# A change to a kernel

A Trainium2 kernel in raw Bass. Each change is traced through the code before it is run; then its result is given, and at the end why.

## The inputs

From the reference program:

~~~python
kernel_name = 'mk_flamingo_gated_d1_seqx_r4_268c7f'
~~~

The reference program's inputs, by name, type and shape:

~~~text
x: float32 [32, 128, 512]
ctx_2048: float32 [32, 128, 512]
g_xattn: float32 [1]
g_ffn: float32 [1]
L0_xattn_q_w: float32 [512, 512]
L0_xattn_q_b: float32 [512]
L0_xattn_k_w: float32 [512, 512]
L0_xattn_k_b: float32 [512]
L0_xattn_v_w: float32 [512, 512]
L0_xattn_v_b: float32 [512]
L0_xattn_k_img_w: float32 [512, 512]
L0_xattn_k_img_b: float32 [512]
L0_xattn_v_img_w: float32 [512, 512]
L0_xattn_v_img_b: float32 [512]
L0_xattn_o_w: float32 [512, 512]
L0_xattn_o_b: float32 [512]
L0_xattn_norm_q_w: float32 [512]
L0_xattn_norm_k_w: float32 [512]
L0_xattn_norm_k_img_w: float32 [512]
L0_ffn_gate_w: float32 [512, 8]
L0_ffn_up_w: float32 [512, 2048]
L0_ffn_down_w: float32 [2048, 512]
L0_ffn_expert_weight: float32 [512, 512]
L0_ffn_ln_gamma: float32 [512]
L0_ffn_ln_beta: float32 [512]
~~~

## The kernel

This version passes the check below. Parts that the changes do not touch are left out, as marked.

~~~python
from contextlib import ExitStack
import concourse.bass as bass
from concourse import mybir
F32 = mybir.dt.float32
F32R = mybir.dt.float32r
ALU = mybir.AluOpType
ACT = mybir.ActivationFunctionType
AX = mybir.AxisListType
P = 128
D = 512
KT = D // P
NH = 16
HD = D // NH
HG = P // HD
NG = NH // HG
EPS_LN = 1e-5
EPS_RMS = 1e-6
DMA = 16
def flamingo_layer(nc, t, out):
    NB = t["x"].shape[0]
    GB = D // P
# ... lines 22 to 25 left out
    def at_least(eng, sem, value, apart=False):
        if isinstance(value, int) and value <= 0:
            return
        eng.wait_ge(sem, value)
        if apart and not isinstance(value, int):
            eng.sem_inc(passed[eng], 1)
    with ExitStack() as whole:
        def sem(name):
            return whole.enter_context(nc.semaphore(name))
        def sb(ctx, name, shape, dt=F32):
            return ctx.enter_context(nc.sbuf_tensor(name, shape, dt))
        wide = whole.enter_context(nc.psum_tensor("wide", [P, NG, D], F32))
        bank = [wide[:, n, :] for n in range(NG)]
        bank += [whole.enter_context(nc.psum_tensor(f"bank{n}", [P, D], F32))[:, :] for n in range(NG, 8)]
        ident = sb(whole, "ident", [P, P])
        gains = sb(whole, "gains", [P, 2])
        tanh_g = sb(whole, "tanh_g", [P, 2])
        powers = sb(whole, "powers", [P, 1])
        s_ident, ld_v = sem("ident_loaded"), sem("bv_and_gains_loaded")
        passed = {e: sem(f"passed_{n}") for n, e in enumerate((nc.sync, nc.tensor, nc.vector, nc.gpsimd))}
        s_tanh = sem("tanh_done")
        s_pow = sem("powers_set")
        def mm3(eng, dst, stat, mov, first=True, last=True, ready=None):
            n = len(stat)
            for k, ((ah, al), (bh, bl)) in enumerate(zip(stat, mov)):
                if ready:
                    ready(k)
                eng.matmul(dst, ah, bh, start=first and k == 0, stop=False)
                eng.matmul(dst, ah, bl, start=False, stop=False)
                mm = eng.matmul(dst, al, bh, start=False, stop=last and k == n - 1)
            return mm
        WN = ("wk", "wq", "wv", "wo")
        W = {n: (sb(whole, n + "_hi", [P, KT, D], F32R), sb(whole, n + "_lo", [P, KT, D], F32R)) for n in WN}
# ... lines 59 to 64 left out
        ff = feed_forward_start(nc, whole, t, x2_dram, bank, ident, tanh_g, powers, W, fx, fy, pair, eight, ring_dram, at_least, mm3)
        block = whole.enter_context(nc.Block())
        with ExitStack() as ctx:
            bk, bq = (pair[:, n, :] for n in range(2))
# ... lines 69 to 72 left out
            junk_k, junk_q = sb(ctx, "junk_k", [P, D]), sb(ctx, "junk_q", [P, D])
# ... lines 74 to 79 left out
            tgbo = sb(ctx, "tgbo", [P, D])
# ... lines 81 to 97 left out
            ld_bk, ld_bq, ld_bo, ld_n = (sem("ld_" + n) for n in ("bk", "bq", "bo", "norms"))
# ... lines 99 to 102 left out
            wh, wl, wl_late, cst = sem("weights_hi"), sem("weights_lo"), sem("late_weights_lo"), sem("row_consts")
# ... lines 104 to 107 left out
            ac_sq, ac_xT, ac_pT, ac_aT, ac_kqT, ac_qf, ac_c, ac_e = (
# ... lines 109 to 111 left out
            BV, BO, BK, BQ, BTX = (bank[n] for n in (4, 5, 6, 7, 7))
# ... lines 113 to 115 left out
            BO_NEXT, BO_LAST = bank[4], bank[3]
            t_first = [sb(ctx, f"tsum{n}", [P, D]) for n in range(4)]
# ... lines 118 to 121 left out
            def is_slot(b, n):
                return isinstance(b, int) and b == n
# ... lines 124 to 151 left out
            def probs_taken(eng, a, g):
                late = a - (NB - 2) if isinstance(a, int) else -1
                if late < 0:
                    at_least(eng, ac_pT, a * NG + (g + 1))
                elif g % 2:
                    at_least(eng, dv_p, 2 * late + g // 2 + 1)
                else:
                    at_least(eng, ac_pT, (NB - 2) * NG + 2 * late + g // 2 + 1)
# ... lines 160 to 172 left out
            def row(eng, dst, src, s):
                eng.dma_start(dst[:, :], t[src].broadcast_to([P, D])).then_inc(s, DMA)
            def cols(a, k):
# ... lines 176 to 184 left out
            def part(n, i, k):
# ... lines 186 to 188 left out
            def _(sp):
                def weight(n):
                    w = t[WN[n]].rearrange("p (k n) -> p k n", k=KT)
                    for k in range(2):
                        half = slice(k * KT // 2, (k + 1) * KT // 2)
                        sp.dma_start(w_stage[n][:, half, :], w[:, half, :]).then_inc(ld_w[n][k], DMA)
                def load(b, par, src, dst, s):
                    sp.dma_start(dst[par][:, :], src[b]).then_inc(s[par], DMA)
# ... lines 197 to 206 stand in the diff
                    row(sp, bv, "bv", ld_v)
                    for n in range(2):
                        sp.dma_start(gains[:, n:n + 1], t[("g_xattn", "g_ffn")[n]].broadcast_to([P, 1])).then_inc(ld_v, DMA)
                    sp.wait_ge(wl, 2 * KT)
                    weight(3)
                    sp.wait_ge(cst, 1)
                    row(sp, tgbo, "bo", ld_bo)
                    sp.wait_ge(dv_xn, 1)
                    load(2, 0, t["x"], xin, ld_x)
                    sp.wait_ge(ac_c, 1)
                    sp.wait_ge(po_c, 1)
                    load(2, 0, t["ctxT"], cin, ld_c)
                def slot(s, par):
# ... lines 220 to 246 left out
                    if has(s + 4):
                        at_least(sp, ac_c, s + 3, apart=True)
                        at_least(sp, po_c, s + 3, apart=True)
                        load(s + 4, par, t["ctxT"], cin, ld_c)
                    if kq_dealt(n):
                        at_least(sp, st_qd, dealt_count(n), apart=True)
                        at_least(sp, dv_qT, n - XD, apart=True)
# ... lines 254 to 259 stand in the diff
                        for m in range(2):
                            sp.wait_ge(st_x2[m], GB // 2 * DMA)
# ... lines 262 to 282 left out
            def _(pe):
# ... lines 284 to 286 left out
                def split_weight(b, n):
                    if not is_slot(b, 0):
                        return None
                    if n < 2:
                        return lambda k: pe.wait_ge(wl, n * KT + k + 1)
                    return lambda k: pe.wait_ge(wl_late, k + 1) if k < KT // 2 else pe.wait_ge(wl, 2 * KT + k - KT // 2 + 1)
                def turn(src, dst, s):
                    for k in range(KT):
                        mm = pe.transpose(cols(dst, k), cols(src, k), ident[:, :])
                    mm.then_inc(s, 1)
# ... lines 297 to 311 left out
                def project_out(o, dst):
                    if is_slot(o, 0):
                        pe.wait_ge(wl, 2 * KT + KT // 2 + KT)
                    at_least(pe, dv_aT, o + 1)
                    mm3(pe, dst, [(aT_hi[:, g, :], aT_lo[:, g, :]) for g in range(NG)], wo).then_inc(pe_O, 1)
# ... lines 317 to 321 left out
                def values(a, par):
                    at_least(pe, dv_vb, a + 1)
                    for g in range(NG):
                        probs_taken(pe, a, g)
                        dst = cols(bpv(a), g)
                        for h in range(HG):
                            mm = pe.matmul(dst[strip(h), :], cols(vb[par], g)[:, strip(h)], cols(pT[:, g, :], h), start=True, stop=True)
                    mm.then_inc(pe_PV, 1)
                def keep_clock(dst, count, width):
# ... lines 331 to 340 stand in the diff
                        scores(s)
                    at_least(pe, po_c, n + 1)
                    if has(s):
                        pe.wait_ge(ac_kqT, direct_count(s, "k"))
                    mm3(pe, BK, cT[1 - par], wk, ready=split_weight(n, 0)).then_inc(pe_K, 1)
                    at_least(pe, dv_xT, n + 1)
                    mm3(pe, BQ, xT, wq, ready=split_weight(n, 1)).then_inc(pe_Q, 1)
                    if has(s):
                        pe.wait_ge(dv_vb, 1)
                        mm3(pe, BV, cT[1 - par], wv).then_inc(pe_V, 1)
# ... lines 351 to 362 left out
                    if not has(s):
                        mm3(pe, BV, cT[1 - par], wv, ready=split_weight(n, 2)).then_inc(pe_V, 1)
                        turn_x(1)
                def slot(s, par):
# ... lines 367 to 373 left out
                    mm3(pe, BK, cT[1 - par], wk).then_inc(pe_K, 1)
# ... lines 375 to 377 left out
                    mm3(pe, BQ, xT, wq).then_inc(pe_Q, 1)
# ... lines 379 to 395 left out
                    mm3(pe, BV, cT[1 - par], wv).then_inc(pe_V, 1)
# ... lines 397 to 401 left out
                def drain(s, a, o):
# ... lines 403 to 408 left out
                    probs_taken(pe, a, 0)
                    ff.turn(pe, 0, t_first)
                    pe.wait_ge(dv_x2, o + 1)
                    turn_probs(a, a % 2, 3)
                    probs_taken(pe, a, 1)
                    ff.turn(pe, 1, t_first)
# ... lines 415 to 435 stand in the diff
            @block.vector
            def _(dve):
                def sub(dst, a, hi):
                    return dve.tensor_tensor(dst, a, hi.bitcast(F32), ALU.subtract)
                def stats(b, par):
                    at_least(dve, ld_x[par], parity_count(b, par))
                    dve.bn_stats(st6[:, :], xin[par][:, :]).then_inc(dv_bs, 1)
                    at_least(dve, po_var, b)
                    at_least(dve, dv_bs, b + 1, apart=True)
                    dve.bn_aggr(mv[:, :], st6[:, :]).then_inc(dv_st, 1)
                def add_bk(n):
                    at_least(dve, pe_K, n + 1)
                    dve.tensor_tensor(as_strips(kb[:, :]), as_strips(BK), by_strip(bk[:, :]), ALU.add).then_inc(dv_kb, 1)
                def add_bq(n):
                    at_least(dve, pe_Q, n + 1)
                    at_least(dve, ac_qf, n)
                    dve.tensor_tensor(as_strips(qb[:, :]), as_strips(BQ), by_strip(bq[:, :]), ALU.add).then_inc(dv_qb, 1)
                def scale_k(n):
# ... lines 454 to 456 left out
                    dve.scalar_tensor_tensor(out=kf[:, :], in0=kb[:, :], scalar=rk[:, 0:1], in1=nqk[:, :],
                                             op0=ALU.mult, op1=ALU.mult).then_inc(dv_kf, 1)
                def normalise(b, par):
# ... lines 460 to 463 left out
                    dve.tensor_scalar(xn[:, :], xin[par][:, :], mv[:, 0:1], rstd[:, 0:1], ALU.subtract, ALU.mult).then_inc(dv_xn, 1)
                def lo_xT(b):
                    at_least(dve, ac_xT, b + 1)
                    if dealt(b):
                        sub(xnT_lo[:, :], x_turned[:, :], xnT_hi[:, :]).then_inc(dv_xT, 1)
                    else:
                        sub(xnT_lo[:, :], BTX, xnT_hi[:, :]).then_inc(dv_xT, 1)
# ... lines 471 to 484 left out
                def maxima(b, g):
                    at_least(dve, pe_S, b + 1)
                    at_least(dve, ac_e, b * NG + (g + 1) - NG)
                    dve.tensor_reduce(nmx[:, g * HG:(g + 1) * HG], bank[g].rearrange("p (h k) -> p h k", h=HG),
                                      AX.X, ALU.max, negate=True).then_inc(dv_mx, 1)
                def inverse(b, g):
                    at_least(dve, ac_e, b * NG + (g + 1))
                    at_least(dve, po_p, b * NG + (g + 1) - NG)
                    hs = slice(g * HG, (g + 1) * HG)
                    dve.reciprocal(rr[:, hs], rs[:, hs]).then_inc(dv_rr, 1)
                def weight_lo(n, k):
                    dve.wait_ge(wh, n * KT + k + 1)
                    sub(part(n, 1, k), staged(n, k), part(n, 0, k)).then_inc(wl, 1)
                def residual_sum(o, par, src):
                    at_least(dve, po_r, o + 1)
                    if has(o - 2):
                        at_least(dve, st_x2[par], parity_count(o - 2, par))
                    at_least(dve, pe_O, o + 1)
                    dve.scalar_tensor_tensor(out=x2[par][:, :], in0=src, scalar=tanh_g[:, 0:1],
                                             in1=xres[par][:, :], op0=ALU.mult, op1=ALU.add).then_inc(dv_x2, 1)
                def split_values(a):
                    at_least(dve, ac_aT, a + 1)
                    at_least(dve, pe_O, a)
                    sub(aT_lo[:, :, :], bpv(a).rearrange("p (g q) -> p g q", g=NG), aT_hi[:, :, :]).then_inc(dv_aT, 1)
                def bias_v(s, par):
                    at_least(dve, pe_V, s + 1)
                    at_least(dve, pe_PV, s - 1)
                    dve.tensor_tensor(vb[par][:, :], BV, bv[:, :], ALU.add).then_inc(dv_vb, 1)
                def before():
                    stats(0, 0)
                    normalise(0, 0)
                    weight_lo(0, 0)
                def take_probs(a, g):
                    at_least(dve, pe_TP, a * NG + (g + 1))
                    dve.tensor_scalar(pT[:, g, :], btp(a, g), 0.0, None, ALU.add).then_inc(dv_p, 1)
                def opening(s, par):
                    n = s + 1
                    starting = not has(s)
# ... lines 523 to 532 stand in the diff
                        add_bk(n)
                        dve.wait_ge(ld_n, 2 * DMA)
# ... lines 535 to 543 stand in the diff
                        stats(2, 0)
                        return
                    for g in range(NG):
                        maxima(s, g)
                    inverse(s, 0)
                    add_bk(n)
                    inverse(s, 1)
                    inverse(s, 2)
                    add_bq(n)
                    scale_k(n)
                    inverse(s, 3)
# ... lines 555 to 565 stand in the diff
                    a, n, o = s - 1, s + 1, s - 2
                    lo_xT(n)
                    if has(o):
                        residual_sum(o, par, BO)
                        inverse(a, 3)
                    add_bk(n)
                    if has(n + 1):
# ... lines 573 to 580 stand in the diff
                        ff.stats(dve, 0, ff_tile(s))
                    if is_slot(s, NB - 2):
                        for m in range(3):
                            ff.up_lo(dve, 0, m)
                    maxima(s, 0)
                    maxima(s, 1)
                    maxima(s, 2)
# ... lines 588 to 597 left out
                def drain(s, a, o):
                    inverse(a, 3)
                    residual_sum(o, o % 2, BO)
                    take_probs(a, 1)
                    maxima(s, 0)
# ... lines 603 to 621 stand in the diff
                    ff.lo_T(dve, 0, 7)
                    ff.sum_2(dve, 0, 0)
# ... lines 624 to 631 stand in the diff
                run(dve, slot, before, drain)
            @block.scalar
            def _(act):
# ... lines 635 to 644 left out
                def hi_ctx(b, par):
                    at_least(act, ld_c[par], parity_count(b, par))
                    at_least(act, pe_V, b - 1)
                    copy(cT_hi[par][:, :], cin[par][:, :]).then_inc(ac_c, 1)
                def take_probs(a, g):
                    at_least(act, pe_TP, a * NG + (g + 1))
                    copy(pT[:, g, :], btp(a, g)).then_inc(ac_pT, 1)
                def exps(b, par, g):
                    at_least(act, dv_mx, b * NG + (g + 1))
                    at_least(act, dv_rr, b * NG + (g + 1) - NG)
                    for h in range(HG):
                        n = g * HG + h
                        i = act.activation(prob[par][:, g, h * P:(h + 1) * P], cols(bank[g], h), ACT.Exp,
                                           bias=nmx[:, n:n + 1], scale=1.0, accum_out=rs[:, n:n + 1])
                    i.then_inc(ac_e, 1)
                def weight_hi(n, k):
# ... lines 661 to 675 stand in the diff
                    at_least(act, dv_kb, n + 1)
                    at_least(act, po_ms, 2 * n - 1)
                    act.activation(junk_k[:, :], kb[:, :], ACT.Square, accum_out=ssk[:, :]).then_inc(ac_sq, 1)
                def square_q(n):
                    at_least(act, dv_qb, n + 1)
                    at_least(act, po_ms, 2 * n)
                    act.activation(junk_q[:, :], qb[:, :], ACT.Square, accum_out=ssq[:, :]).then_inc(ac_sq, 1)
# ... lines 683 to 698 left out
                def hi_aT(a):
                    at_least(act, pe_PV, a + 1)
                    at_least(act, pe_O, a)
                    copy(aT_hi[:, :, :], bpv(a).rearrange("p (g q) -> p g q", g=NG)).then_inc(ac_aT, 1)
                def opening(s, par):
                    n = s + 1
                    if not has(s):
                        square_k(0)
                        act.wait_ge(cst, 1)
# ... lines 708 to 715 left out
                        hi_ctx(1, 1)
# ... lines 717 to 719 left out
                    act.activation(tanh_g[:, :], gains[:, :], ACT.Tanh).then_inc(s_tanh, 1)
                    exps(s, par, 0)
# ... lines 722 to 732 stand in the diff
                        weight_hi(3, k)
                def slot(s, par):
# ... lines 735 to 737 left out
                    if is_slot(s, 1):
                        act.wait_ge(wl, KT)
# ... lines 740 to 792 left out
            def _(pool):
                def power(r, m, got, count, s):
                    at_least(pool, got, count)
                    pool.tensor_tensor(r[:, :], m[:, :], powers[:, 0:1], ALU.pow).then_inc(s, 1)
                def inv_rms(i, ss, m, r, scale):
                    at_least(pool, ac_sq, i, apart=True)
                    pool.tensor_scalar(m[:, :], ss[:, :], scale / D, scale * EPS_RMS, ALU.mult, ALU.add).then_inc(po_ms, 1)
                    power(r, m, po_ms, i, po_ri)
                def lo_ctx(b, par):
                    at_least(pool, ac_c, b + 1)
                    pool.tensor_tensor(cT_lo[par][:, :], cin[par][:, :], cT_hi[par][:, :].bitcast(F32), ALU.subtract).then_inc(po_c, 1)
                def inv_std(b):
                    at_least(pool, dv_xn, b)
                    at_least(pool, dv_st, b + 1, apart=True)
                    pool.tensor_scalar(var[:, :], mv[:, 1:2], EPS_LN, None, ALU.add).then_inc(po_var, 1)
                    power(rstd, var, po_var, b + 1, po_rs)
                def divide(b, par, g):
                    at_least(pool, dv_rr, b * NG + (g + 1))
                    p = prob[par][:, g, :].rearrange("p (h k) -> p h k", h=HG)
                    r = rr[:, g * HG:(g + 1) * HG].unsqueeze(2).broadcast_to([P, HG, P])
                    pool.tensor_tensor(p, p, r, ALU.mult).then_inc(po_p, 1)
                def before():
                    pool.memset(powers[:, :], -0.5).then_inc(s_pow, 1)
# ... lines 816 to 819 left out
                def weight_lo(n, k):
                    pool.wait_ge(wh, n * KT + k + 1)
                    pool.tensor_tensor(part(n, 1, k), staged(n, k), part(n, 0, k).bitcast(F32), ALU.subtract).then_inc(wl_late, 1)
# ... lines 823 to 826 left out
                def residual(a, par):
                    if is_slot(a, 0):
                        pool.wait_ge(cst, 2)
                    at_least(pool, ld_r[par], parity_count(a, par))
                    pool.tensor_tensor(xres[par][:, :], xres[par][:, :], tgbo[:, :], ALU.add).then_inc(po_r, 1)
                def opening(s, par):
                    n = s + 1
                    if not has(s):
# ... lines 835 to 837 left out
                        weight_lo(2, 0)
                        weight_lo(2, 1)
                        lo_ctx(1, 1)
                        inv_std(2)
                        return
                    divide(s, par, 0)
# ... lines 844 to 852 stand in the diff
                        return opening(s, par)
                    a, n, o = s - 1, s + 1, s - 2
                    if has(o):
                        divide(a, 1 - par, 3)
# ... lines 857 to 870 left out
                    if is_slot(s, NB - 3):
                        ff.x_sums(pool, 0, 0, t_first)
                    if is_slot(s, NB - 2):
                        ff.x_sums(pool, 0, 1, t_first)
                    divide(s, par, 0)
                    divide(s, par, 1)
                    divide(s, par, 2)
# ... lines 878 to 885 stand in the diff
                    pool.wait_ge(pe_S, NB)
                    residual(s, s % 2)
                run(pool, slot, before, drain)
        with ExitStack() as ctx:
            feed_forward(nc, ctx, block, ff, t, out, x2_dram, xn_dram, ring_dram, bank, ident, tanh_g, powers, dv_x2, st_x2, at_least, mm3)
def feed_forward_start(nc, whole, t, x2_dram, bank, ident, tanh_g, powers, W, fx, fy, pair, eight, ring_dram, at_least, mm3):
    NB = t["x"].shape[0]
    NI = t["up"].shape[1] // D
    NE = t["gate"].shape[1] // KT
    GB = D // P
    NQ = NI // 2
    H = D // 2
    NC = 7
    NS = NI + KT
    def sb(name, shape, dt=F32):
        return whole.enter_context(nc.sbuf_tensor(name, shape, dt))
    def sem(name):
        return whole.enter_context(nc.semaphore(name))
# ... lines 904 to 914 left out
    xT_hi, xT_lo = W["wv"]
    tT_hi, tT_lo = W["wq"]
    u_hi = [flat(W["wk"][0][:, :, :])[:, 0:NC * H], eight[:, 0:NC * H]]
    u_lo = [flat(W["wk"][1][:, :, :])[:, 0:NC * H], eight[:, NC * H:2 * NC * H]]
    ring = [(W["wo"][0][:, r, :], W["wo"][1][:, r, :]) for r in range(KT)]
    xn = [fx[:, n, :] for n in range(GB)]
# ... lines 921 to 927 stand in the diff
    ring_moved = [sem(f"ring_moved{n}") for n in range(KT)]
    uh, ul, us, usl, qh, ql = (sem("f_" + n) for n in ("uh", "ul", "us", "usl", "qh", "ql"))
    fcst, ld_g, ga_zeroed = (sem("f_" + n) for n in ("consts", "ld_g", "ga_zeroed"))
# ... lines 931 to 934 left out
    pe_T, pe_G, pe_TG, pe_P, pe_R, pe_E = (sem("fpe_" + n) for n in ("T", "G", "TG", "P", "R", "E"))
    ac_T, ac_G, ac_P, ac_h, ac_m = (sem("fac_" + n) for n in ("T", "G", "P", "h", "m"))
    dv_T, dv_tr, dv_bs, dv_st, dv_xn, dv_top, dv_s, dv_U, dv_h, dv_l, dv_y, dv_yb, dv_ys, dv_a, dv_o = (
        sem("fdv_" + n) for n in ("T", "tr", "bs", "st", "xn", "top", "s", "U", "h", "l", "y", "yb", "ys", "a", "o"))
    po_var, po_rs, po_r, po_yv, po_ys, po_t = (sem("fpo_" + n) for n in ("var", "rs", "r", "yv", "ys", "t"))
# ... lines 940 to 1008 left out
    def turn(pe, i, t_tiles):
        kind, j = T_FIRST[i]
        if kind == "x":
            pe.wait_ge(dv_xn, X_ORDER.index(j) + 1)
            src = xn[j]
        else:
            pe.wait_ge(po_t, 4 * (j // 2 + 1))
            src = t_tiles[j][:, :]
        same = [n for n in range(i) if T_BANK[n] == T_BANK[i]]
        if same:
            pe.wait_ge(dv_T, same[-1] + 1)
        for k in range(KT):
            mm = pe.transpose(bank[T_BANK[i]][:, k * P:(k + 1) * P], src[:, k * P:(k + 1) * P], ident[:, :])
        mm.then_inc(pe_T, 1)
# ... lines 1023 to 1026 left out
    def product(pe, q, b, half, a, moving):
        stat = [tuple(w[q][:, a * H + kk * P:a * H + (kk + 1) * P] for w in (u_hi, u_lo)) for kk in range(2)]
        mm3(pe, bank[b][:, half * H:(half + 1) * H], stat, moving).then_inc(pe_P, 1)
# ... lines 1030 to 1073 left out
    def hi_T(act, g, i):
# ... lines 1075 to 1082 left out
        act.activation(runs(g, t_place(g, i, xT_hi, tT_hi)), blocks(g, turned(g, i)), ACT.Copy).then_inc(ac_T, 1)
    def lo_T(dve, g, i):
        at_least(dve, ac_T, g * NT + (i + 1))
        dve.tensor_tensor(runs(g, t_place(g, i, xT_lo, tT_lo)), blocks(g, turned(g, i)),
                          runs(g, t_place(g, i, xT_hi, tT_hi)).bitcast(F32), ALU.subtract).then_inc(dv_T, 1)
# ... lines 1088 to 1099 left out
    def up_hi(act, q, m):
# ... lines 1101 to 1104 left out
        elif m == 1:
            staged(act, p + 1)
            act.activation(u_hi[q][:, D:D + H], stage_at(p + 1)[:, H:D], ACT.Copy).then_inc(uh, 1)
        else:
            act.wait_ge(us, 4 * (q + 1))
            act.activation(u_hi[q][:, D + H:NC * H], sums_at(q), ACT.Copy).then_inc(uh, 1)
    def up_lo(eng, q, m):
        p = 2 * q
        eng.wait_ge(uh, 3 * q + m + 1)
        s = slice(0, D) if m == 0 else slice(D, D + H) if m == 1 else slice(D + H, NC * H)
        src = stage_at(p) if m == 0 else stage_at(p + 1)[:, H:D] if m == 1 else sums_at(q)
        eng.tensor_tensor(u_lo[q][:, s], src, u_hi[q][:, s].bitcast(F32), ALU.subtract).then_inc(usl if m == 2 else ul, 1)
    def up_sums(pool, q):
# ... lines 1118 to 1125 left out
        pool.tensor_tensor(s1, b1, b2, ALU.add).then_inc(us, 1)
# ... lines 1127 to 1131 left out
    def x_sums(pool, g, jj, t_tiles):
# ... lines 1133 to 1136 left out
        pool.tensor_tensor(ta[:, 0:H], xb[:, 0:H], xa[:, 0:H], ALU.subtract).then_inc(po_t, 1)
        pool.tensor_tensor(tb[:, 0:H], xb[:, H:D], xb[:, 0:H], ALU.subtract).then_inc(po_t, 1)
        at_least(pool, po_t, done + 1, apart=True)
        pool.tensor_tensor(ta[:, H:D], xb[:, H:D], ta[:, 0:H], ALU.subtract).then_inc(po_t, 1)
        at_least(pool, po_t, done + 3, apart=True)
        pool.tensor_tensor(tb[:, H:D], ta[:, H:D], xa[:, H:D], ALU.subtract).then_inc(po_t, 1)
    def stats(dve, g, pos):
        j = X_ORDER[pos]
        at_least(dve, ld_x[j], g * DMA + KT * DMA)
        dve.bn_stats(st6[:, :], xn[j]).then_inc(dv_bs, 1)
# ... lines 1147 to 1149 left out
        dve.bn_aggr(mv[:, :], st6[:, :]).then_inc(dv_st, 1)
    def normalise(eng, g, pos):
        j = X_ORDER[pos]
        at_least(eng, po_rs, g * GB + (pos + 1))
        eng.tensor_scalar(xn[j], xn[j], mv[:, 0:1], rstd[:, 0:1], ALU.subtract, ALU.mult).then_inc(dv_xn, 1)
    def inv_std(pool, g, pos):
        at_least(pool, dv_xn, g * GB + pos)
        at_least(pool, dv_st, g * GB + (pos + 1), apart=True)
        pool.tensor_scalar(var[:, :], mv[:, 1:2], EPS_LN, None, ALU.add).then_inc(po_var, 1)
        at_least(pool, po_var, g * GB + (pos + 1))
        pool.tensor_tensor(rstd[:, :], var[:, :], powers[:, 0:1], ALU.pow).then_inc(po_rs, 1)
# ... lines 1161 to 1173 left out
    def copy_5(act, g, q):
        n = g * NQ + q
        at_least(act, pe_P, n * NC + 3)
        act.activation(c[q % 2][:, 1, H:D], bank[6][:, 0:H], ACT.Copy).then_inc(ac_P, 1)
    def sum_2(dve, g, q):
# ... lines 1179 to 1184 left out
        dve.tensor_tensor(cc[:, 0, H:D], bank[5][:, 0:H], cc[:, 0, 0:H], ALU.add).then_inc(dv_U, 1)
    def sums_all(dve, g, q):
# ... lines 1187 to 1190 left out
        dve.tensor_tensor(c11, bank[4][:, H:D], c11, ALU.add).then_inc(dv_U, 1)
        at_least(dve, pe_P, n * NC + 6)
        dve.tensor_tensor(c21, bank[5][:, H:D], c12, ALU.add).then_inc(dv_U, 1)
        at_least(dve, ac_P, n * 2 + 2)
        at_least(dve, dv_U, n * NC + 3)
        dve.tensor_tensor(c12, c12, c22, ALU.add).then_inc(dv_U, 1)
        at_least(dve, dv_U, n * NC + 4)
        dve.tensor_tensor(c22, c21, c22, ALU.add).then_inc(dv_U, 1)
        at_least(dve, pe_P, n * NC + 7)
        dve.tensor_tensor(c12, bank[6][:, H:D], c12, ALU.add).then_inc(dv_U, 1)
        at_least(dve, dv_U, n * NC + 5)
        dve.tensor_tensor(c21, c21, bank[7][:, 0:H], ALU.subtract).then_inc(dv_U, 1)
    def squares(dve, g, q):
        n, cc = g * NQ + q, c[q % 2]
        for m in range(2):
            at_least(dve, dv_U, n * NC + 6 + m)
            dve.scalar_tensor_tensor(out=cc[:, m, :], in0=cc[:, m, :], scalar=0.0, in1=cc[:, m, :],
                                     op0=ALU.max, op1=ALU.mult).then_inc(dv_h, 1)
    class start:
        pass
    start.GB, start.NB, start.NE, start.NI, start.NQ, start.NC, start.NS, start.NT, start.H = (
        GB, NB, NE, NI, NQ, NC, NS, NT, H)
# ... lines 1213 to 1217 left out
    start.up_hi, start.up_lo, start.up_sums, start.x_sums = up_hi, up_lo, up_sums, x_sums
    start.copy_1, start.copy_5, start.sum_2, start.sums_all, start.squares = copy_1, copy_5, sum_2, sums_all, squares
    start.ac_G, start.ac_h, start.ac_m, start.ac_P, start.ac_T = ac_G, ac_h, ac_m, ac_P, ac_T
    start.dv_a, start.dv_h, start.dv_l, start.dv_o, start.dv_s, start.dv_T, start.dv_tr, start.dv_top = (
        dv_a, dv_h, dv_l, dv_o, dv_s, dv_T, dv_tr, dv_top)
    start.dv_U, start.dv_xn, start.dv_y, start.dv_yb, start.dv_ys = dv_U, dv_xn, dv_y, dv_yb, dv_ys
    start.pe_E, start.pe_G, start.pe_P, start.pe_R, start.pe_T, start.pe_TG = pe_E, pe_G, pe_P, pe_R, pe_T, pe_TG
    start.po_r, start.po_t, start.po_ys, start.po_yv = po_r, po_t, po_ys, po_yv
    start.st_n, start.st_o, start.ld_r, start.ld_t, start.fcst, start.ld_g = st_n, st_o, ld_r, ld_t, fcst, ld_g
    start.ga, start.gamma, start.beta, start.lg = ga, gamma, beta, lg
    start.hT_hi, start.hT_lo, start.xT_hi, start.xT_lo, start.xn, start.y, start.pair = (
        hT_hi, hT_lo, xT_hi, xT_lo, xn, y, pair)
    start.pair_of, start.dealt_rows = pair_of, dealt_rows
    start.hi_T, start.lo_T, start.turn, start.turn_blocks, start.upward = hi_T, lo_T, turn, turn_blocks, upward
# ... lines 1232 to 1235 left out
def feed_forward(nc, ctx, block, ff, t, out, x2_dram, xn_dram, ring_dram, bank, ident, tanh_g, powers, dv_x2, st_x2,
                 at_least, mm3):
    NB, NI, NE, GB, NQ, NC, NS, NT, H, static = ff.NB, ff.NI, ff.NE, ff.GB, ff.NQ, ff.NC, ff.NS, ff.NT, ff.H, ff.static
    NGRP = NB // GB
    NX = NI - 2
    def sb(name, shape, dt=F32):
        return ctx.enter_context(nc.sbuf_tensor(name, shape, dt))
    for q in range(2, NQ):
        for part, w in (("hi", ff.u_hi), ("lo", ff.u_lo)):
            w.append(sb(f"up{q}_{part}", [P, NC * H], F32R)[:, :])
    ff.c.append(sb("c1", [P, 2, D]))
    top, route = sb("top", [P, GB, 8]), sb("route", [P, GB])
    yvar = sb("yvar", [P, GB])
    yst6, ymv, yrstd = sb("yst6", [P, GB, 6]), sb("ymv", [P, GB, 2]), sb("yrstd", [P, GB])
    def run(eng, group, before=None, after=None):
# ... lines 1251 to 1271 left out
    def expert_part(g, k):
        if is_last(g):
            return ff.u_hi[k][:, 0:D], ff.u_lo[k][:, 0:D]
        return ff.ring[(NX + k) % KT]
# ... lines 1276 to 1280 left out
    def store_last(eng, j, part):
        eng.wait_ge(ff.dv_o, (NGRP - 1) * GB + (j + 1))
# ... lines 1283 to 1285 left out
    def _(sp):
# ... lines 1287 to 1352 left out
        def after():
            for j in range(GB):
                store_last(sp, j, 0)
            for j in range(GB):
                sp.wait_ge(ff.st_o[j], (NGRP - 1 + KT) * DMA)
        run(sp, group, before, after)
    @block.tensor
    def _(pe):
# ... lines 1361 to 1372 left out
        def turn_logits(g):
# ... lines 1374 to 1376 left out
            pe.transpose(BTG[:, 0:P], ff.lg[:, :], ident[:, :]).then_inc(ff.pe_TG, 1)
# ... lines 1378 to 1394 left out
        def experts(g):
            at_least(pe, ff.dv_U, (g + 1) * NQ * NC)
            for k in range(KT):
                ring_ready(g, NX + k)
                for j in range(GB):
                    c = slice(j * P, (j + 1) * P)
                    mm = mm3(pe, bank[4 + j], [(ff.xT_hi[:, k, c], ff.xT_lo[:, k, c])], [expert_part(g, k)],
                             first=k == 0, last=k == KT - 1)
                mm.then_inc(ff.pe_R, 1)
        def expert(g, j):
            c = slice(j * P, (j + 1) * P)
# ... lines 1406 to 1413 stand in the diff
                    ff.upward(pe, g, q, (lambda: turn_logits(g)) if q == 1 else None)
                if q == 0:
# ... lines 1416 to 1430 left out
    def _(act):
# ... lines 1432 to 1440 left out
        def logits(g):
            at_least(act, ff.pe_G, g + 1)
            copy(ff.lg[:, :], bank[1][:, 0:P]).then_inc(ff.ac_G, 1)
        def weigh(g, j):
            at_least(act, ff.dv_s, g + 1)
            at_least(act, ff.pe_R, (g + 1) * NS - 2)
            act.activation(ff.y[j], bank[4 + j], ACT.Copy, scale=route[:, j:j + 1]).then_inc(ff.ac_m, 1)
        def evict(g, j):
            at_least(act, ff.pe_R, g * NS + NI)
            at_least(act, ff.st_o[j], g * DMA)
            copy(ff.y[j], bank[j]).then_inc(ff.ac_m, 1)
# ... lines 1452 to 1500 left out
    def _(dve):
# ... lines 1502 to 1505 left out
        def routing(g):
            at_least(dve, ff.pe_TG, g + 1)
            at_least(dve, ff.ac_m, g * GB, apart=True)
            for j in range(GB):
                i = dve.max(top[:, j, :], bank[2][:, j * (P // GB):j * (P // GB) + NE])
            i.then_inc(ff.dv_top, 1)
            at_least(dve, ff.dv_top, g + 1)
            dve.tensor_tensor(route[:, :], top[:, :, 0], top[:, :, 1], ALU.add).then_inc(ff.dv_s, 1)
        def add(g, j):
# ... lines 1515 to 1525 stand in the diff
            at_least(dve, ff.dv_yb, g * GB + (j + 1), apart=True)
            dve.bn_aggr(ymv[:, j, :], yst6[:, j, :]).then_inc(ff.dv_ys, 1)
        def centre(g, j):
            at_least(dve, ff.dv_ys, g * GB + (j + 1))
            dve.scalar_tensor_tensor(out=ff.y[j], in0=ff.y[j], scalar=ymv[:, j, 0:1], in1=ff.gamma[:, :],
                                     op0=ALU.subtract, op1=ALU.mult).then_inc(ff.dv_a, 1)
        def result(g, j):
# ... lines 1533 to 1535 left out
            dve.scalar_tensor_tensor(out=ff.y[j], in0=ff.y[j], scalar=yrstd[:, j:j + 1], in1=res(g, j),
                                     op0=ALU.mult, op1=ALU.add).then_inc(ff.dv_o, 1)
# ... lines 1538 to 1577 left out
        def group(g):
# ... lines 1579 to 1610 left out
            if not last:
# ... lines 1612 to 1617 left out
                ff.turn_blocks(dve, g + 1, GB + 2)
                ff.turn_blocks(dve, g + 1, GB + 3)
                for i in range(GB, NT):
# ... lines 1621 to 1628 stand in the diff
            result(g, GB - 1)
        run(dve, group)
    @block.gpsimd
    def _(pool):
        def scale_y(g, j):
            at_least(pool, ff.dv_ys, g * GB + (j + 1), apart=True)
            pool.tensor_scalar(yvar[:, j:j + 1], ymv[:, j, 1:2], EPS_LN, None, ALU.add).then_inc(ff.po_yv, 1)
            at_least(pool, ff.po_yv, g * GB + (j + 1))
            pool.tensor_tensor(yrstd[:, j:j + 1], yvar[:, j:j + 1], powers[:, 0:1], ALU.pow).then_inc(ff.po_ys, 1)
        def residual(g, j):
# ... lines 1639 to 1642 left out
            pool.tensor_tensor(res(g, j), res(g, j), ff.beta[:, :], ALU.add).then_inc(ff.po_r, 1)
# ... lines 1644 to 1682 left out
            next_sums(g, 1)
        def after():
# ... lines 1685 to 1691 stand in the diff
    import concourse.bacc as bacc
    from concourse.bass_utils import run_bass_kernel_spmd
# ... lines 1694 to 1731 left out
~~~

## The check

Each version is built for the chip and then run in the instruction-level simulator with its race detector on. The run must end, and the outputs must be finite and agree with the reference within bounds. A version can fail by a data race, a semaphore race, a deadlock, NaN or inf, wrong values, a read of memory that it has not written, or a refusal by the build. The simulator fills memory that was never written with NaN and refuses most reads of bytes that still belong to an earlier tile.

## Change 1, to the kernel above

~~~diff
--- before.py
+++ after.py
@@ -197,10 +197,14 @@
                 def before():
                     ff.q_first(sp)
                     load(0, 0, t["x"], xin, ld_x)
-                    sp.dma_start(ident[:, :], t["ident"]).then_inc(s_ident, DMA)
                     load(0, 0, t["ctxT"], cin, ld_c)
                     weight(0)
+                    sp.dma_start(ident[:, :], t["ident"]).then_inc(s_ident, DMA)
                     weight(1)
+                    row(sp, bk, "bk", ld_bk)
+                    row(sp, tgbo, "nq", ld_n)
+                    row(sp, junk_q, "nk", ld_n)
+                    row(sp, bq, "bq", ld_bq)
                     load(1, 1, t["x"], xin, ld_x)
                     weight(2)
                     load(1, 1, t["ctxT"], cin, ld_c)
@@ -254,6 +258,8 @@
                         sp.dma_start(q_dealt[:, :], qd_dram[1 - par]).then_inc(ld_qd, DMA)
                     if ff.has_half(s - 3):
                         ff.q_store(sp, s - 3, 1 - par)
+                    if is_slot(s, 1):
+                        sp.wait_ge(wl, 2 * KT + KT // 2 + KT)
                     if ff.has_half(s - 1):
                         ff.q_load(sp, s - 1, 1 - par)
                     if is_slot(s, NB - 9):
@@ -331,10 +337,10 @@
                     for n in range(count):
                         pe.matmul(dst[:, 0:width], cols(cT_hi[0], n % KT), cT_hi[0][:, 0:width], start=True, stop=True)
                 def before():
+                    pe.wait_ge(ac_c, 1)
+                    keep_clock(BV, 8, D)
                     pe.wait_ge(s_ident, DMA)
                     turn_x(0)
-                    pe.wait_ge(ac_c, 1)
-                    keep_clock(BV, 4, D)
                 def opening(s, par):
                     n = s + 1
                     if has(s):
@@ -415,21 +421,24 @@
                     probs_taken(pe, a, 2)
                     values(a, a % 2)
                     ff.turn(pe, 2, t_first)
+                    pe.wait_ge(ac_e, s * NG + 1)
+                    ff.turn(pe, 3, t_first)
                     project_out(a, BO_NEXT)
                     pe.wait_ge(ac_e, s * NG + 2)
                     turn_probs(s, s % 2, 0)
-                    ff.turn(pe, 3, t_first)
+                    ff.turn(pe, 4, t_first)
                     pe.wait_ge(ac_e, s * NG + 3)
                     turn_probs(s, s % 2, 1)
-                    ff.turn(pe, 4, t_first)
+                    ff.turn(pe, 5, t_first)
                     pe.wait_ge(ac_e, s * NG + 4)
                     turn_probs(s, s % 2, 2)
-                    ff.turn(pe, 5, t_first)
+                    ff.turn(pe, 6, t_first)
                     probs_taken(pe, s, 0)
                     turn_probs(s, s % 2, 3)
-                    ff.turn(pe, 6, t_first)
+                    probs_taken(pe, s, 1)
+                    ff.turn(pe, 7, t_first)
+                    pe.wait_ge(ff.dv_T, 4)
                     values(s, s % 2)
-                    ff.turn(pe, 7, t_first)
                     pe.wait_ge(dv_x2, a + 1)
                     ff.upward(pe, 0, 0, lambda: project_out(s, BO_LAST))
                 run(pe, slot, before, drain)
@@ -523,10 +532,11 @@
                     if has(s):
                         dve.wait_ge(ld_v, 3 * DMA)
                         bias_v(s, par)
-                    lo_xT(n)
                     if starting:
                         for k in range(1, KT):
                             weight_lo(0, k)
+                    lo_xT(n)
+                    if starting:
                         for k in range(KT):
                             weight_lo(1, k)
                         dve.wait_ge(ld_bk, DMA)
@@ -535,9 +545,9 @@
                         dve.tensor_tensor(as_strips(nqk[:, :]), by_strip(tgbo[:, :]), by_strip(junk_q[:, :]), ALU.mult).then_inc(cst, 1)
                         dve.wait_ge(cst, 1)
                         dve.wait_ge(ld_bq, DMA)
+                        add_bq(n)
                         scale_k(n)
                         stats(1, 1)
-                        add_bq(n)
                         normalise(n + 1, par)
                         for k in range(KT // 2, KT):
                             weight_lo(2, k)
@@ -555,11 +565,6 @@
                     normalise(n + 1, par)
                     stats(s + 3, 1 - par)
                     bias_v(n, 1 - par)
-                    for k in range(KT):
-                        weight_lo(3, k)
-                    dve.wait_ge(ld_bo, DMA)
-                    dve.wait_ge(s_tanh, 1)
-                    dve.tensor_scalar(tgbo[:, :], tgbo[:, :], tanh_g[:, 0:1], None, ALU.mult).then_inc(cst, 1)
                 def slot(s, par):
                     if isinstance(s, int) and s < 1:
                         return opening(s, par)
@@ -573,8 +578,17 @@
                         normalise(n + 1, par)
                     if kq_dealt(s):
                         turn_q(s)
+                    if is_slot(s, 1):
+                        dve.wait_ge(ld_bo, DMA)
+                        dve.wait_ge(s_tanh, 1)
+                        dve.tensor_scalar(tgbo[:, :], tgbo[:, :], tanh_g[:, 0:1], None, ALU.mult).then_inc(cst, 1)
+                        for k in range(KT // 2):
+                            weight_lo(3, k)
                     add_bq(n)
                     scale_k(n)
+                    if is_slot(s, 1):
+                        for k in range(KT // 2, KT):
+                            weight_lo(3, k)
                     if has(s + 3):
                         stats(s + 3, 1 - par)
                     if ff_tile(s) is not None:
@@ -603,19 +617,19 @@
                     take_probs(a, 3)
                     maxima(s, 1)
                     maxima(s, 2)
+                    inverse(s, 0)
                     split_values(a)
+                    maxima(s, 3)
                     ff.lo_T(dve, 0, 0)
-                    maxima(s, 3)
-                    inverse(s, 0)
                     inverse(s, 1)
                     ff.lo_T(dve, 0, 1)
                     inverse(s, 2)
-                    residual_sum(a, a % 2, BO_NEXT)
                     ff.lo_T(dve, 0, 2)
+                    take_probs(s, 1)
                     inverse(s, 3)
-                    take_probs(s, 1)
                     ff.lo_T(dve, 0, 3)
                     ff.lo_T(dve, 0, 4)
+                    residual_sum(a, a % 2, BO_NEXT)
                     take_probs(s, 3)
                     ff.lo_T(dve, 0, 5)
                     ff.lo_T(dve, 0, 6)
@@ -624,8 +638,8 @@
                     split_values(s)
                     ff.up_lo(dve, 1, 0)
                     ff.up_lo(dve, 1, 1)
+                    ff.up_lo(dve, 1, 2)
                     ff.sums_all(dve, 0, 0)
-                    ff.up_lo(dve, 1, 2)
                     residual_sum(s, s % 2, BO_LAST)
                     ff.squares(dve, 0, 0)
                     ff.prepare(dve)
@@ -661,15 +675,10 @@
                     act.wait_ge(ld_w[n][k * 2 // KT], DMA)
                     copy(part(n, 0, k), staged(n, k)).then_inc(wh, 1)
                 def before():
-                    row(act, bk, "bk", ld_bk)
-                    row(act, tgbo, "nq", ld_n)
-                    row(act, junk_q, "nk", ld_n)
-                    row(act, bq, "bq", ld_bq)
                     hi_ctx(0, 0)
-                    weight_hi(0, 0)
+                    for k in range(KT):
+                        weight_hi(0, k)
                     hi_xT(0)
-                    for k in range(1, KT):
-                        weight_hi(0, k)
                     for k in range(KT):
                         weight_hi(1, k)
                 def square_k(n):
@@ -722,11 +731,11 @@
                     exps(s, par, 1)
                     square_k(n)
                     exps(s, par, 2)
+                    hi_ctx(n + 1, par)
                     exps(s, par, 3)
                     square_q(n)
                     scale_q(n)
                     take_kT(n)
-                    hi_ctx(n + 1, par)
                     take_qT(n)
                     hi_xT(n + 1)
                     for k in range(KT):
@@ -844,9 +853,9 @@
                     inv_rms_k(n)
                     divide(s, par, 1)
                     divide(s, par, 2)
+                    lo_ctx(n + 1, par)
                     inv_rms_q(n)
                     divide(s, par, 3)
-                    lo_ctx(n + 1, par)
                     inv_std(s + 3)
                 def slot(s, par):
                     if isinstance(s, int) and s < 1:
@@ -878,8 +887,8 @@
                 def drain(s, a, o):
                     divide(a, a % 2, 3)
                     divide(s, s % 2, 0)
+                    divide(s, s % 2, 1)
                     residual(a, a % 2)
-                    divide(s, s % 2, 1)
                     divide(s, s % 2, 2)
                     divide(s, s % 2, 3)
                     ff.up_sums(pool, 1)
@@ -921,7 +930,7 @@
     y = [fy[:, n, :] for n in range(GB)]
     X_ORDER = (0, 2, 1, 3)
     T_FIRST = (("x", 0), ("x", 1), ("t", 0), ("t", 1), ("t", 2), ("t", 3), ("x", 2), ("x", 3))
-    T_BANK = (6, 7, 5, 6, 7, 5, 7, 7)
+    T_BANK = (6, 7, 5, 0, 6, 5, 7, 2)
     NT = len(T_FIRST)
     ld_s = [sem(f"ld_s{n}") for n in range(GB)]
     ld_q, st_q = ([sem(f"{s}{n}") for n in range(2)] for s in ("ld_q", "st_q"))
@@ -1406,8 +1415,9 @@
             if j == 0:
                 pe.wait_ge(ff.ld_e, KT * 2 * DMA)
                 pe.wait_ge(ff.dv_U, (g + 1) * NQ * NC)
-            mm3(pe, bank[4 + j], [(ff.xT_hi[:, k, c], ff.xT_lo[:, k, c]) for k in range(KT)],
-                [expert_part(g, k) for k in range(KT)]).then_inc(ff.pe_E, 1)
+            for cols in (slice(0, H), slice(H, D)) if j == GB - 1 else (slice(0, D),):
+                mm3(pe, bank[4 + j][:, cols], [(ff.xT_hi[:, k, c], ff.xT_lo[:, k, c]) for k in range(KT)],
+                    [tuple(w[:, cols] for w in expert_part(g, k)) for k in range(KT)]).then_inc(ff.pe_E, 1)
         def group(g):
             for q in range(NQ):
                 if not (is_first(g) and q == 0):
@@ -1515,11 +1525,21 @@
             at_least(dve, ff.pe_R, g * NS + NS)
             at_least(dve, ff.ac_m, g * GB + (j + 1))
             dve.tensor_tensor(ff.y[j], bank[j], ff.y[j], ALU.add).then_inc(ff.dv_y, 1)
-        def weigh_add(g, j):
-            at_least(dve, ff.pe_E, j + 1)
+        def weigh_add(g, j, cols=slice(0, D), part=0):
+            at_least(dve, ff.pe_E, j + 1 + part)
             at_least(dve, ff.ac_m, g * GB + (j + 1))
-            dve.scalar_tensor_tensor(out=ff.y[j], in0=bank[4 + j], scalar=route[:, j:j + 1], in1=ff.y[j],
+            y = ff.y[j][:, cols]
+            dve.scalar_tensor_tensor(out=y, in0=bank[4 + j][:, cols], scalar=route[:, j:j + 1], in1=y,
                                      op0=ALU.mult, op1=ALU.add).then_inc(ff.dv_y, 1)
+        def last_stats(g, part, cols):
+            at_least(dve, ff.dv_y, g * GB + GB + part)
+            dve.bn_stats(yst6[:, part, :], ff.y[GB - 1][:, cols]).then_inc(ff.dv_yb, 1)
+        def add_eps(g, j):
+            at_least(dve, ff.dv_ys, g * GB + (j + 1))
+            dve.tensor_scalar(yvar[:, j:j + 1], ymv[:, j, 1:2], EPS_LN, None, ALU.add).then_inc(ff.po_yv, 1)
+        def last_mean(g):
+            at_least(dve, ff.dv_yb, g * GB + GB + 1)
+            dve.bn_aggr(ymv[:, GB - 1, :], yst6[:, 0:2, :]).then_inc(ff.dv_ys, 1)
         def y_stats(g, j):
             at_least(dve, ff.dv_y, g * GB + (j + 1))
             dve.bn_stats(yst6[:, j, :], ff.y[j]).then_inc(ff.dv_yb, 1)
@@ -1621,8 +1641,15 @@
                     ff.lo_T(dve, g + 1, i)
                 return
             for j in range(GB):
-                weigh_add(g, j)
-                y_stats(g, j)
+                if j < GB - 1:
+                    weigh_add(g, j)
+                    y_stats(g, j)
+                else:
+                    for part, cols in enumerate((slice(0, H), slice(H, D))):
+                        weigh_add(g, j, cols, part)
+                        last_stats(g, part, cols)
+                    last_mean(g)
+                add_eps(g, j)
                 centre(g, j)
                 if j > 0:
                     result(g, j - 1)
@@ -1685,7 +1712,8 @@
             for j in range(GB):
                 residual(NGRP - 1, j)
             for j in range(GB):
-                scale_y(NGRP - 1, j)
+                at_least(pool, ff.po_yv, (NGRP - 1) * GB + (j + 1))
+                pool.tensor_tensor(yrstd[:, j:j + 1], yvar[:, j:j + 1], powers[:, 0:1], ALU.pow).then_inc(ff.po_ys, 1)
         run(pool, group, None, after)
 def kernel(**inputs):
     import numpy as np
~~~

### Trace

1. The hunks in order.
- SP `before`: `ident` moves after `weight(0)`; the rows bk, nq (into `tgbo`), nk (into `junk_q`) and bq move here from ACT.
- SP slot 1: new wait `wl >= 2*KT + KT//2 + KT` = 14 before `ff.q_load`.
- PE `before`: `keep_clock(BV, 8, D)` (bank 4) goes before `turn_x(0)`.
- PE drain: the turns 3..7 move up one place, with new waits on `ac_e`, `probs_taken(s, 1)` and `dv_T >= 4`.
- DVE opening: `weight_lo(0, 1..3)` before `lo_xT`; `add_bq` before `scale_k`; `weight_lo(3, *)` and the `tgbo` scaling leave for slot 1.
- DVE drain: reordered. ACT: weight 0 halves before `hi_xT`, `hi_ctx` earlier. Pool: `lo_ctx` and `divide(s, 1)` earlier.
- `T_BANK` becomes (6,7,5,0,6,5,7,2).
- Last group: expert 3's product is split in two column halves of bank 7; DVE weighs and measures each half; `add_eps` moves from Pool to DVE.

2. Row loads. Does `tgbo` take "bo" before "nq" is used? SP waits `cst >= 1` before `row(sp, tgbo, "bo", ld_bo)`, and `cst` rises with the product that reads `tgbo` and `junk_q`. DVE waits `ld_n >= 2*DMA`, the full count of both loads. ACT's `act.wait_ge(cst, 1)` stands after `square_k(0)` and before the q side can overwrite `junk_q`. Closed.

3. `wl`. DVE gives 4 (weight 0), 4 (weight 1), 2 (weight 2, k=2,3) and 4 (weight 3): 14. SP in slot 1 and `project_out(0)` both want 14. DVE reaches 12 before `add_bq(2)` and 14 after `scale_k(2)`. `ld_bo` was issued in SP's `before`, and `s_tanh` comes in ACT's opening(0), so SP's wait holds back nothing printed that DVE needs. Pool's `residual(0)` waits `cst >= 2`, set in slot 1 before `add_bq`. DVE's `normalise(3)` ahead of it needs Pool's `inv_std(3)`, issued in opening(0). No cycle appears there.

4. Opening. ACT does `hi_ctx(0)`, the four `weight_hi(0)`, then `hi_xT(0)`; DVE takes `wh` 1..4, then `ac_xT`. PE gates `keep_clock` on `ac_c >= 1`, which is when `cT_hi[0]` is written, and `turn_x(0)` on `s_ident`. `add_bq(0)` needs pe_Q 1, which needs wl 8 and dv_xT 1, both issued earlier on DVE. Sound.

5. `hi_ctx(2, 0)` between exps 2 and 3 waits `pe_V >= 1`, met by V(0) in opening(-1). That is also PE's last printed use of context 0. Pool's `lo_ctx(2, 0)` waits `ac_c >= 3`, now produced before exps 3. Pool's preceding `divide(0, 2)` needs inverse 2, which needs exps 2. Fine.

6. Drain banks. Turn 3 into bank 0 follows `ac_e >= s*NG+1`, when exps have emptied bank 0. Turn 4 into bank 6 needs dv_T 1, turn 5 into bank 5 needs dv_T 3, turn 6 into bank 7 needs dv_T 2, all from `same[-1] + 1`. Turn 7 into bank 2 follows `ac_e >= s*NG+4` and `probs_taken(s, 1)`. The bodies of `btp` and `bpv` are left out; the added waits suit bank 2 for group 1 and bank 0 for `values(s)`.

7. Drain cycle? DVE: `maxima(s, 3)`, `lo_T 0`, inverse 1, `lo_T 1`, inverse 2, `lo_T 2`, `take_probs(s, 1)`, inverse 3, `lo_T 3`, `lo_T 4`. PE reaches `turn_probs(s, 1)` after turn 4, which needs dv_T 1; turn 5 needs dv_T 3, before `take_probs` in DVE order. `values(s)` waits dv_T 4, reached after inverse 3, which needs exps 3. `residual_sum(a)` needs Pool's `residual(a)`, behind `divide(s, 1)`, behind inverse 1, earlier on DVE. PE's `dv_x2 >= a+1` before `upward` protects bank 4. `up_lo(1, 2)` before `sums_all` needs ACT's uh 6; ACT's drain is left out. No cycle in printed lines.

8. Last statistics. For j=3, `pe_E` is 4 after half 0 and 5 after half 1; `weigh_add` waits `j + 1 + part` = 4, 5. `dv_y` is base+4 and +5, matching `GB + part`. `dv_yb` ends base+5, matching `last_mean`. `yst6[:, 0]` and `[:, 1]` are reused only after `add_eps(g, 0)` and `(g, 1)` have waited for `dv_ys`, so their aggregates have been taken. Two equal halves of 256 aggregate to the right mean and variance.

9. `po_yv` now rises from DVE in the last group, from Pool in earlier ones. Pool's `po_ys` follows its own wait on `po_yv`. The waits at the head of `result` are left out; it reads `yrstd`, so `po_ys` is the likely link. In the last group Pool waits `(NGRP-1)*GB + j + 1`, and DVE gives one per j. Counts agree.

10. Bank 7 in the split expert. PE issues twelve matmuls into `bank[7][:, 0:256]`, then `pe_E` reaches 4, then twelve into `bank[7][:, 256:512]` with no wait between the passes of the `for cols` loop. DVE's `weigh_add(g, 3, 0:256, 0)` starts at `pe_E >= 4` and reads bank 7, partitions 0..127. Is the read ordered with the second half's writes? `pe_E >= 5` comes only before the other half's read, and PE waits for no `dv_y`. Nothing orders them.

11. Do disjoint columns save it? The Trainium skill's PSUM page states that a TensorE write and a VectorE read in one bank and quadrant collide even at disjoint columns, that hardware does not arbitrate, and that the guard must go by bank × quadrant. Before the change, DVE read bank 7 only after its whole product. The second half's `start=True` clears only written-bits, so the first half's data survive; the fault is the concurrent access itself.

12. Could DVE always be late? It does j=2's weigh, stats, `add_eps`, centre and result first, while PE does j=3's halves. That is timing, not an order. `product` also uses halves of banks 4 to 7, but `upward`, which may hold waits, is left out, so it neither excuses nor condemns the split.

13. Weighing. The counts, stage reuse and drain order hold in the printed lines. The one unguarded access is DVE's read of bank 7 columns 0:256 against PE's writes to 256:512. The forecast is a bank conflict, unless the detector compares bytes alone, in which case the version would pass.

Verdict before the run: it fails with a data race (chance of passing: 48 in 100).

### Result

The version failed with a data race.

~~~text
PsumBankConflict: PSUM bank conflict (core 0): DVE READ(bank7) and the earlier PE WRITE(bank7) both use PSUM bank 7, partitions 0-31, and nothing orders them: the earlier instruction is PE instruction #8052 and engine DVE is only synchronized with PE instructions through #8040.
Prior Instruction I-9020 :  PE Matmult out=[dt.float32@bank7_set+256:[[512, 128], [1, 256]]] in=[dt.float32r@up3_hi_set+256:[[1792, 128], [1, 256]], dt.float32r@wv_lo_set+1920:[[2048, 128], [1, 128]]] start_tensor_calc=False stop_tensor_calc=True tile_size=(128, 128) tile_position=(0, 0)  update:S[fpe_E]++1
Current Instruction I-10993 : DVE TensorScalarPtr wait:S[fac_m]>=32 out=[dt.float32@fy_set+1536:[[2048, 128], [1, 256]]] in=[dt.float32@bank7_set:[[512, 128], [1, 256]], dt.float32@route_set+3:[[4, 128], [1, 1]], dt.float32@fy_set+1536:[[2048, 128], [1, 256]]] op0=AluOpType.mult reverse0=False op1=AluOpType.add reverse1=False apply_transpose=False is_tensor_scalar_addr=False is_scalar_tensor_tensor=True is_tensor_tensor_scan=False negate_second_output=False  update:S[fdv_y]++1
~~~

## Trying a fix

Steps 10 and 11 found it: DVE I-10993 reads `bank7` columns 0:256, synchronized with PE only through #8040, the likely end of the first half, while #8052 (I-9020) ends the second half at `bank7_set+256`. The halves need separate banks; `bank[4]` is free once `dv_y` counts expert 0.

~~~diff
--- before.py
+++ after.py
@@ -1416,6 +1416,8 @@
                 pe.wait_ge(ff.ld_e, KT * 2 * DMA)
                 pe.wait_ge(ff.dv_U, (g + 1) * NQ * NC)
-            for cols in (slice(0, H), slice(H, D)) if j == GB - 1 else (slice(0, D),):
-                mm3(pe, bank[4 + j][:, cols], [(ff.xT_hi[:, k, c], ff.xT_lo[:, k, c]) for k in range(KT)],
+            for part, cols in enumerate((slice(0, H), slice(H, D)) if j == GB - 1 else (slice(0, D),)):
+                if part:
+                    pe.wait_ge(ff.dv_y, g * GB + 1)
+                mm3(pe, bank[4 if part else 4 + j][:, cols], [(ff.xT_hi[:, k, c], ff.xT_lo[:, k, c]) for k in range(KT)],
                     [tuple(w[:, cols] for w in expert_part(g, k)) for k in range(KT)]).then_inc(ff.pe_E, 1)
         def group(g):
@@ -1530,5 +1532,5 @@
             at_least(dve, ff.ac_m, g * GB + (j + 1))
             y = ff.y[j][:, cols]
-            dve.scalar_tensor_tensor(out=y, in0=bank[4 + j][:, cols], scalar=route[:, j:j + 1], in1=y,
+            dve.scalar_tensor_tensor(out=y, in0=bank[4 if part else 4 + j][:, cols], scalar=route[:, j:j + 1], in1=y,
                                      op0=ALU.mult, op1=ALU.add).then_inc(ff.dv_y, 1)
         def last_stats(g, part, cols):
~~~

The first half stays in bank 7 and the second goes to bank 4, so the reads and writes that overlap use different banks. PE's new wait asks for `dv_y` at `g * GB + 1`, which `weigh_add(g, 0)` gives after `pe_E` 1, so it closes no cycle in printed lines. `y_stats(g, 0)` waits for the same count, which orders the later increments. The remaining risk is a fault after this point, in left-out waits of `result` or in the output values. Chance of passing: 86 in 100.

The patched version passed the check.

The run confirms the bank conflict and that the patched version passes in the simulator; it was not run on a chip. The patch cures the fault: the two halves no longer share a bank, so DVE's first read may still overlap PE's second half. The try's sentence that the halves need separate banks holds only if that overlap is kept: with both halves in bank 7, an order between DVE's first read and PE's second half would also remove the conflict. It gives up only PE's freedom to start that half before `weigh_add(g, 0)` has read bank 4, an order the reuse of bank 4 needs. No hunk of change 1 was tested alone.

## Why change 1 failed

The PSUM page of the Trainium skill gives the deciding rule: accesses by two engines are guarded by bank and quadrant, not by column. Before the change, one `pe_E` increment followed the whole product of expert 3 and kept DVE's read after all of bank 7's writes. On a chip, the page reports `PSUM_COLLISION` and mostly wrong reads for such a pair even at disjoint columns, so harm is possible whenever the two overlap in time.

The trace in hindsight. The forecast was right. Steps 10 and 11 decided it. One detail of step 12 is false: the pass for j=2 calls `result(g, j - 1)`, so the result done before the split's first read is j=1's, and j=2's comes after it; the conclusion does not rest on that. The result settles step 13's doubt, "unless the detector compares bytes alone": it reports a bank conflict on disjoint columns. Step 9's `po_ys` link rested on the left-out head of `result`, step 6 on the left-out `btp` and `bpv`, and step 7 on ACT's left-out drain. The patched version leaves those places as they are, and it passes.

To carry over. When one matmul product is split into column halves with a semaphore increment each, check whether the first half's reader can run while the second half is written to the same PSUM bank and quadrant; disjoint columns do not separate them.
